# A change to a kernel

A Trainium2 kernel in raw Bass for eight cores. Each change is traced through the code before it is run; then its result is given, and at the end why.

## The inputs

From the reference program:

~~~python
kernel_name = 'mk_adj_resnorm_d1_adj_256_2a7fae'
_drawn_inputs = setup_inputs
def setup_inputs(seed: int = 0):
    np.random.seed(seed)
    _w = jnp.asarray
    def _rec_inputs():
        import jax
        import jax.numpy as jnp
        _gk = jax.random.key(seed)
        x = -0.0005207 + 1.001 * jax.random.normal(jax.random.fold_in(_gk, 1), (8, 2048, 256), jnp.float32)
        _w = (1.0 + jnp.arange(2048, dtype=jnp.float32)) ** -0.5
        _w = _w / _w.mean()
        _pij = jnp.clip(0.0078125 * _w[:, None] * _w[None, :], 0.0, 1.0)
        _a = jax.random.uniform(jax.random.fold_in(_gk, 2), (8, 2048, 2048)) < _pij
        adj = _a.astype(jnp.int32)
        return x, adj
    x, adj = _rec_inputs()
    def _L0_gnn_setup():
        import jax, jax.numpy as jnp
        import numpy as np
        B, N, D = (8, 1024, 256)
        H, HO = (4, 64)
        T = 5
        NEG = -1000000000.0
        EPS = 1e-06
        key = jax.random.key(seed)
        ks = jax.random.split(key, 6)
        nodes_embed = jax.random.normal(ks[0], (B, N, D), dtype=jnp.float32)
        node_adj = jax.random.randint(ks[1], (B, N, N), 0, T + 1)
        W = jax.random.normal(ks[2], (H, D, HO), dtype=jnp.float32) * (1.0 / np.sqrt(D))
        a_src = jax.random.normal(ks[3], (H, T, HO), dtype=jnp.float32) * 0.1
        a_dst = jax.random.normal(ks[4], (H, T, HO), dtype=jnp.float32) * 0.1
        bias = jnp.zeros((H, HO), dtype=jnp.float32)
        ln_gamma = jnp.ones((H, HO), dtype=jnp.float32)
        ln_beta = jnp.zeros((H, HO), dtype=jnp.float32)
        return {'nodes_embed': nodes_embed, 'node_adj': node_adj, 'W': W, 'a_src': a_src, 'a_dst': a_dst, 'bias': bias, 'ln_gamma': ln_gamma, 'ln_beta': ln_beta}
    _L0_gnn_all = _L0_gnn_setup()
    _L0_gnn_in = {k: v for k, v in _L0_gnn_all.items() if k in ('W', 'a_src', 'a_dst', 'bias', 'ln_gamma', 'ln_beta', )}
    del _L0_gnn_all
    return {
        "x": x,
        "adj": adj,
        "L0_gnn_W": _L0_gnn_in["W"],
        "L0_gnn_a_src": _L0_gnn_in["a_src"],
        "L0_gnn_a_dst": _L0_gnn_in["a_dst"],
        "L0_gnn_bias": _L0_gnn_in["bias"],
        "L0_gnn_ln_gamma": _L0_gnn_in["ln_gamma"],
        "L0_gnn_ln_beta": _L0_gnn_in["ln_beta"],
    }
def setup_inputs(seed=0):
    import zlib
    import numpy as np
    out = dict(_drawn_inputs(seed))
    spreads = {'L0_gnn_bias': (0.0, 0.1), 'L0_gnn_ln_gamma': (1.0, 0.2), 'L0_gnn_ln_beta': (0.0, 0.1)}
    factors = {}
    for name, (base, spread) in spreads.items():
        noise = np.random.default_rng([zlib.crc32(name.encode()), seed]).standard_normal(out[name].shape)
        drawn = base * np.exp(spread * noise) if base else spread * noise
        out[name] = jnp.asarray(drawn.astype(out[name].dtype))
    for name, factor in factors.items():
        out[name] = (out[name] * factor).astype(out[name].dtype)
    return out
~~~

## The kernel

This version passes the check below. Parts that the changes do not touch are left out, as marked.

~~~python
import numpy as np
from contextlib import ExitStack
import concourse.bass as bass
from concourse import mybir
F32 = mybir.dt.float32
F16 = mybir.dt.float16
BF16 = mybir.dt.bfloat16
F8 = mybir.dt.float8e4
U32 = mybir.dt.uint32
I32 = mybir.dt.int32
ALU = mybir.AluOpType
ACT = mybir.ActivationFunctionType
AX = mybir.AxisListType
CORES = 8
P = 128
EDGE4 = 0x38383838
NOT_EDGE4 = 0xC7C7C7C7
BIG = 2.0 ** 100
QUANTUM = 1.5 * 2.0 ** -40
SCALE = 4096.0
TINY = 2.0 ** -90
SLOPE = 0.01
EPS_HEAD = 1e-6
EPS_OUT = 1e-5
NEG = -1e9
SPAN_LIMIT = 11.0
LOW_LIMIT = 60.0
SIZE_LIMIT = 1e6
H_LIMIT = 15.9
HALVES = 2
WARM_BEATS = 80
ORDER = [(half, h) for half in range(2) for h in range(4)]
FEATURE_ORDER = list(range(8, 16)) + list(range(8))
OPERAND_ORDER = (0, 2, 1, 3)
MASK_SLOTS = 4
UNIT_STEPS = 28
OUT_STEPS = 4
FIRST_STORES = 16 * 4
class Steps:
    def __init__(self, sem):
        self.sem, self.base, self.n = sem, 0, 0
    def rebase(self, base):
        self.base, self.n = base, 0
    def chain(self, eng, ins):
        ins.then_inc(self.sem, 1)
        self.n += 1
        eng.wait_ge(self.sem, self.base + self.n)
def wait(eng, sem, value):
    if value > 0:
        eng.wait_ge(sem, value)
def adj_resnorm(nc, x, adj, x_cols, adj_cols, w, w_rows, w_cols, a_cols, a_src, a_dst, bias, gamma, beta, out):
    with nc.sbuf_tensor("flag", [1, 1], I32) as flag, nc.semaphore("y_out") as stored:
        fast_pass(nc, flag, stored, x, x_cols, adj_cols, w_rows, w_cols, a_cols, bias, gamma, beta, out)
        general_pass(nc, flag, stored, x, adj, w, a_src, a_dst, bias, gamma, beta, out)
def fast_pass(nc, flag, y_out, x, x_cols, adj_cols, w_rows, w_cols, a_cols, bias, gamma, beta, out):
    _, N, D = x.shape
    H, HO = gamma.shape
    KB = D // P
    TILES = N // P
    Q = TILES // 4
    HALF = N // HALVES
    HT = HALF // P
    UNITS = HALVES * H
    E1 = HO + 1
    SC = 2 * H
    WE = D + SC
    assert (N, D, H, HO) == (2048, 256, 4, 64) and TILES * SC == P
    TAIL = [(0, 4), (4, 4)]
    ctx = ExitStack()
    with ctx:
        def sb(name, shape, dt=F32):
            return ctx.enter_context(nc.sbuf_tensor(name, shape, dt))
        def sem(name):
            return ctx.enter_context(nc.semaphore(name))
        Mt = sb("Mt", [P, HALVES, Q, HALF, 4], F8)
        Gm = sb("Gm", [P, MASK_SLOTS, HALF, 4], F8)
        Lm = sb("Lm", [P, MASK_SLOTS, HALF, 4], F8)
        Us = sb("Us", [P, Q, HALF, 4], F8)
        Xh = [sb(f"Xh{i}", [P, TILES, 4 * E1], F16) for i in range(H)]
        sB = sb("sB", [P, H, HALF])
        hx = sb("hx", [P, TILES, H, E1])
        xT = sb("xT", [P, Q, KB, 512])
        xr = xT[:].rearrange("p q k i -> p (q k i)").rearrange("p (t d) -> p t d", d=D)
        low = sb("low", [P, HT, E1])
        Tt = sb("Tt", [P, TILES // 2, E1])
        We = sb("We", [P, KB, WE])
        wc = sb("wc", [P, H // 2, D])
        aa = sb("aa", [P, H // 2, 2])
        ac = sb("ac", [P, H // 2, 4])
        ones = sb("ones", [P, P], BF16)
        ident = sb("ident", [P, P])
        rowsS = sb("rowsS", [P, P])
        dd = sb("dd", [P, H, TILES])
        sm = sb("sm", [P, H, TILES])
        hf = sb("hf", [P, H, E1])
        hpart = sb("hpart", [P, H, E1], BF16)
        hs = sb("hs", [P, H, E1], BF16)
        gammaB = sb("gammaB", [P, D])
        betaB = sb("betaB", [P, D])
        biasB = sb("biasB", [P, D])
        sd = sb("sd", [P, H, 2, TILES])
        dpos = sb("dpos", [P, H, TILES])
        Bx = sb("Bx", [P, 2, H, TILES])
        rowf = sb("rowf", [P, H, TILES])
        pm = sb("pm", [P, 2 * SC])
        mx = sb("mx", [2 * SC, 1])
        mmb = sb("mmb", [P, 2 * SC])
        rd = sb("rd", [P, HT])
        st = sb("st", [P, HT, 6])
        mv1 = sb("mv1", [P, UNITS, HT, 2])
        rs1 = sb("rs1", [P, UNITS, HT])
        st2 = sb("st2", [P, HT, 12])
        mv = sb("mv", [P, HT, 2])
        mvt = sb("mvt", [P, HT, 2])
        mvh = sb("mvh", [P, HT, 2])
        rs2 = sb("rs2", [P, HT])
        rst = sb("rst", [P, HT])
        rsh = sb("rsh", [P, HT])
        nmr = sb("nmr", [P, 2, HT])
        epsH = sb("epsH", [P, 1])
        epsO = sb("epsO", [P, 1])
        primed = sb("primed", [P, 1])
        xpart = sb("xpart", [P, KB, Q])
        xtot = sb("xtot", [P, KB])
        place = sb("place", [P, 3])
        seen = sb("seen", [P, HALF], U32)
        viol = sb("viol", [P, 4])
        guard = sb("guard", [P, 16])
        acc = ctx.enter_context(nc.psum_tensor("acc", [P, 8, 512], F32))
        tiles = acc[:].rearrange("p b (t e) -> p (b t) e", t=2)
        SPREAD, MISC = 4, 6
        rows_d = nc.dram_tensor("score_rows", [P, P], F32).ap()
        w_in = sem("w_in")
        we_in = sem("we_in")
        a_in = sem("a_in")
        const_in = sem("const_in")
        x_in = [sem(f"x_in{j}") for j in range(Q)]
        adj_in = [sem(f"adj_in{m}") for m in range(HALVES * Q)]
        rows_out = sem("rows_out")
        sB_in = [sem(f"sB_in{n}") for n in range(UNITS)]
        xr_in = [sem(f"xr_in{i}") for i in range(HALVES)]
        made = sem("made")
# ... lines 143 to 159 left out
        mx_spread = sem("mx_spread")
        sd_turned = sem("sd_turned")
        rows_set = sem("rows_set")
        mean_full = sem("mean_full")
        hs_done = sem("hs_done")
        dd_done = sem("dd_done")
        exp_done = sem("exp_done")
        bx_done = sem("bx_done")
        x_prep0 = sem("x_prep0")
        x_prep = sem("x_prep")
        u_done = sem("u_done")
        gl_done = sem("gl_done")
        used = sem("used")
        acc_free = sem("acc_free")
        var1 = sem("var1")
        std1 = sem("std1")
        ln1 = sem("ln1")
        res = sem("res")
        var2 = sem("var2")
        std2 = sem("std2")
        varh = sem("varh")
        stdh = sem("stdh")
        vart = sem("vart")
        stdt = sem("stdt")
        nm_done = sem("nm_done")
        y_done = sem("y_done")
        y_last = sem("y_last")
        v_step = sem("v_step")
        p_step = sem("p_step")
        flag_in = sem("flag_in")
        flag_sum = sem("flag_sum")
        flag_set = sem("flag_set")
        def words(t, i, w):
            return t[:, i:i + w].rearrange("p w i c -> p (w i c)").bitcast(U32)
        def edge_words(m, w=1):
            return words(Mt[:, m // Q], m % Q, w)
        def rows_of(t):
            return t[0].rearrange("(t p) d -> p t d", p=P)
        block = ctx.enter_context(nc.Block())
        @block.sync
        def _(sp):
            sp.dma_start(aa[:], a_cols.rearrange("i e g s -> (i e) g s")).then_inc(a_in, 16)
            for j in range(2):
                sp.dma_start(xT[:, j], x_cols[j]).then_inc(x_in[j], 16)
            sp.dma_start(We[:, :, 0:D], w_rows).then_inc(we_in, 16)
            for j in range(2, Q):
                sp.dma_start(xT[:, j], x_cols[j]).then_inc(x_in[j], 16)
            for dst, src in ((biasB, bias), (gammaB, gamma), (betaB, beta)):
                sp.dma_start(dst[:], src.rearrange("(o h) e -> o (h e)", o=1).to_broadcast([P, D])).then_inc(const_in, 16)
            sp.wait_ge(rows_set, 1)
            sp.dma_start(rows_d, rowsS[:]).then_inc(rows_out, 16)
            sp.wait_ge(rows_out, 16)
            flat = rows_d.rearrange("(h s t) p -> h s (t p)", h=H, s=2)
            def load_scores(n):
                half, h = ORDER[n]
                if n >= H:
                    sp.wait_ge(u_done, 4 * (n - H) + 4)
                src = flat[h, 0:1, half * HALF:(half + 1) * HALF]
                sp.dma_start(sB[:, h, :], src.to_broadcast([P, HALF])).then_inc(sB_in[n], 16)
            for n in range(2, H):
                load_scores(n)
            sp.wait_ge(h_full, TILES)
            sp.wait_ge(sB_full, 4)
            sp.wait_ge(x_summed, Q)
            for half in range(HALVES):
                sp.wait_ge(adj_in[2 * half + 5], 16)
                sp.dma_start(xr[:, half * HT:(half + 1) * HT, :], rows_of(x)[:, half * HT:(half + 1) * HT, :]
                             ).then_inc(xr_in[half], 16)
            for n in range(H, UNITS):
                load_scores(n)
            def store(ready, value, t0, nt):
                sp.wait_ge(ready, value)
                sp.dma_start(rows_of(out)[:, t0:t0 + nt, :], xr[:, t0:t0 + nt, :]).then_inc(y_out, 16)
            store(y_done, 1, 0, HT)
            store(y_done, 2, HT, 4)
            store(y_last, 1, HT + 4, 2)
            store(y_last, 2, HT + 6, 2)
        @block.gpsimd
        def _(pool):
            ps = Steps(p_step)
            G = nc.gpsimd
            def chain(ins):
                ps.chain(pool, ins)
            chain(G.memset(ident[:], 0.0))
            G.affine_select(out=ident[:], in_=ident[:], compare_op=ALU.not_equal, fill=1.0,
                            base=0, pattern=[[-1, P]], channel_multiplier=1).then_inc(made, 1)
            pool.wait_ge(made, 1)
            def load_edges(m):
                pool.dma_start(Mt[:, m // Q, m % Q], adj_cols[m]).then_inc(adj_in[m], 16)
            def operands(h, j, t0, nt):
                ts = slice(t0, t0 + nt)
                t = Tt[:, 0:nt]
                hi, lo = Xh[h][:, ts, 2 * E1 * j:2 * E1 * j + E1], Xh[h][:, ts, 2 * E1 * j + E1:2 * E1 * (j + 1)]
                factors = Bx[:, j, h, ts].unsqueeze(2).to_broadcast([P, nt, E1])
                chain(G.tensor_tensor(t, hx[:, ts, h, :], factors, ALU.mult))
                chain(G.tensor_scalar(hi, t, 1.0, 0.0, ALU.mult, ALU.add))
                return G.tensor_tensor(lo, t, hi, ALU.subtract)
            def residual_in(half):
                pool.wait_ge(xr_in[half], 16)
                for t in range(half * HT, (half + 1) * HT, 2):
                    v = xr[:, t:t + 2, :]
                    chain(G.tensor_tensor(v, v, betaB[:].unsqueeze(1).to_broadcast([P, 2, D]), ALU.add))
            def head_apply(n):
                half, h = ORDER[n]
                shape = [P, HT, HO]
                pool.wait_ge(ln1, n + 1)
                v = hx[:, half * HT:(half + 1) * HT, h, 0:HO]
                y = xr[:, half * HT:(half + 1) * HT, h * HO:(h + 1) * HO]
                chain(G.tensor_tensor(v, v, mv1[:, n, :, 0:1].to_broadcast(shape), ALU.subtract))
                chain(G.tensor_tensor(v, v, rs1[:, n].unsqueeze(2).to_broadcast(shape), ALU.mult))
                chain(G.tensor_tensor(v, v, gammaB[:, h * HO:(h + 1) * HO].unsqueeze(1).to_broadcast(shape), ALU.mult))
                G.tensor_tensor(y, y, v, ALU.add).then_inc(res, 1)
            pool.wait_ge(x_in[2], 16)
            for m in range(4):
                load_edges(m)
            pool.wait_ge(bx_done, 1)
            for i, q in enumerate(OPERAND_ORDER):
                pool.wait_ge(h_out, FEATURE_ORDER.index(4 * q + 3) + 1)
                chain(operands(0, 0, 4 * q, 4))
                operands(0, 1, 4 * q, 4).then_inc(x_prep0, 1)
                pool.wait_ge(x_prep0, i + 1)
            for h in range(1, H):
                for g in range(2):
                    if h < 3:
                        load_edges(2 + 2 * h + g)
                    chain(operands(h, 0, 8 * g, 8))
                    operands(h, 1, 8 * g, 8).then_inc(x_prep, 1)
                    pool.wait_ge(x_prep, 2 * (h - 1) + g + 1)
            pool.wait_ge(const_in, 16 * 3)
            residual_in(0)
            for n in range(4):
                head_apply(n)
            residual_in(1)
            for n in range(4, UNITS - 1):
                head_apply(n)
        @block.scalar
        def _(act):
            act.dma_start(wc[:], w_cols).then_inc(w_in, 16)
            def sum_features(j):
                act.wait_ge(x_in[j], 16)
                junk = Gm[:, j].rearrange("p i c -> p (i c)").bitcast(F32).rearrange("p (k i) -> p k i", k=KB)
                for kb in range(KB):
                    last = nc.scalar.activation(junk[:, kb], xT[:, j, kb, :], ACT.Copy,
                                                accum_out=xpart[:, kb, j:j + 1])
                last.then_inc(x_summed, 1)
            def compare(n, q):
                h, k = ORDER[n][1], 4 * n + q
                if n == 0:
                    act.wait_ge(d_done, q + 1)
                if q == 0:
                    if n < 2:
                        act.wait_ge(sB_set, 2 * n + 2)
                    else:
                        act.wait_ge(sB_in[n], 16)
                wait(act, gl_done, k - 3)
                for c in range(4):
                    last = nc.scalar.activation(Us[:, q, :, c], sB[:, h, :], ACT.Relu,
                                                bias=dpos[:, h, 4 * q + c:4 * q + c + 1], scale=BIG, saturate=False)
                last.then_inc(u_done, 1)
            def deviation(src, dst, src_sem, dst_sem, value, eps):
                act.wait_ge(src_sem, value)
                nc.scalar.activation(dst, src, ACT.Sqrt, bias=eps[:, 0:1], scale=1.0).then_inc(dst_sem, 1)
            def head_deviation(n):
                deviation(mv1[:, n, :, 1], rs1[:, n], var1, std1, n + 1, epsH)
            def normalise(half, t0, nt, rs, value):
                act.wait_ge(nm_done, value)
                for t in range(t0, t0 + nt):
                    v = xr[:, half * HT + t, :]
                    last = nc.scalar.activation(v, v, ACT.Identity, bias=nmr[:, half, t:t + 1], scale=rs[:, t:t + 1])
                last.then_inc(y_done, 1)
            act.wait_ge(dset, 1)
            nc.scalar.activation(primed[:], epsH[:], ACT.Exp)
            for j in range(Q - 1):
                sum_features(j)
            for n in range(UNITS):
                for q in range(Q):
                    compare(n, q)
                    if (n, q) == (0, 0):
                        sum_features(Q - 1)
                    if (n, q) == (0, 2):
                        act.wait_ge(dd_done, 1)
                        for dst, src, scale in ((Bx[:, 0], dd[:], 1.0), (Bx[:, 1], dd[:], SLOPE), (rowf[:], sm[:], SLOPE - 1.0)):
                            nc.scalar.activation(dst, src, ACT.Exp, scale=scale).then_inc(exp_done, 1)
                    if 2 <= n < 7 and q == 3:
                        head_deviation(n - 2)
                    if (n, q) == (7, 2):
                        head_deviation(5)
                        deviation(mv[:, :, 1], rs2[:], var2, std2, 1, epsO)
            head_deviation(6)
            normalise(0, 0, HT, rs2, 1)
            for g, (t0, nt) in enumerate(TAIL):
                deviation(mvh[:, t0:t0 + nt, 1], rsh[:, t0:t0 + nt], varh, stdh, g + 1, epsH)
                deviation(mvt[:, t0:t0 + nt, 1], rst[:, t0:t0 + nt], vart, stdt, g + 1, epsO)
                if g == 0:
                    normalise(1, t0, nt, rst, 2)
        @block.tensor
        def _(pe):
            pe.wait_ge(ones_set, 1)
            for _ in range(WARM_BEATS):
                nc.tensor.matmul(acc[:, MISC + 1, 0:P], ones[:], ones[:], start=True, stop=True)
            pe.wait_ge(w_in, 16)
            pe.wait_ge(ac_set, 2)
            for kb in range(KB):
                for g in range(H // 2):
                    at = SC * kb + 4 * g
                    last = nc.tensor.matmul(acc[:, MISC, at:at + 4], wc[:, g, kb * P:(kb + 1) * P], ac[:, g, :],
                                            start=True, stop=True)
            last.then_inc(ws_full, 1)
            pe.wait_ge(ws_done, 1)
            def spread_scores(h, c):
                pe.wait_ge(x_in[c], 16)
                for kb in range(KB):
                    w = We[:, kb, D + 2 * h:D + 2 * h + 1].to_broadcast([P, P])
                    last = nc.tensor.matmul(acc[:, SPREAD + c, :], w, xT[:, c, kb, :], start=(kb == 0), stop=(kb == KB - 1))
                last.then_inc(sB_full, 1)
            def scores(q):
                pe.wait_ge(x_in[q], 16)
                for c in range(4):
                    for kb in range(KB):
                        last = nc.tensor.matmul(acc[:, MISC + q % 2, c * SC:(c + 1) * SC], xT[:, q, kb, c * P:(c + 1) * P],
                                                We[:, kb, D:WE], start=(kb == 0), stop=(kb == KB - 1))
                last.then_inc(s_full, 1)
            def project(i):
                t = FEATURE_ORDER[i]
                cols = WE if t >= HT else D
                wait(pe, h_out, i - 3)
                pe.wait_ge(x_in[t // 4], 16)
                for kb in range(KB):
                    last = nc.tensor.matmul(acc[:, i % 4, 0:cols], xT[:, t // 4, kb, t % 4 * P:(t % 4 + 1) * P],
                                            We[:, kb, 0:cols], start=(kb == 0), stop=(kb == KB - 1))
                last.then_inc(h_full, 1)
# ... lines 391 to 402 left out
            pe.wait_ge(mx_done, 1)
            nc.tensor.matmul(acc[:, MISC, 256:256 + 2 * SC], mx[:].to_broadcast([2 * SC, P]), ident[0:2 * SC, 0:2 * SC],
                             start=True, stop=True).then_inc(mx_spread, 1)
            project(10)
# ... lines 407 to 412 left out
            for kb in range(KB):
                last = nc.tensor.matmul(acc[:, MISC + 1, 0:D], xtot[:, kb:kb + 1].to_broadcast([P, P]), We[:, kb, 0:D],
                                        start=(kb == 0), stop=(kb == KB - 1))
            last.then_inc(mean_full, 1)
# ... lines 417 to 420 left out
            def sums(n, q):
                h, k = ORDER[n][1], 4 * n + q
                pe.wait_ge(gl_done, k + 1)
                if n == 0:
                    pe.wait_ge(x_prep0, max(OPERAND_ORDER.index(i) for i in range(q + 1)) + 1)
# ... lines 426 to 429 left out
                if q == 0:
                    wait(pe, acc_free, n - 1)
                for t in range(HT):
                    to = tiles[:, 8 * (n % 2) + t]
                    for c in range(4):
                        upper, lower = (m[:, k % MASK_SLOTS, t * P:(t + 1) * P, c] for m in (Gm, Lm))
                        v = Xh[h][:, 4 * q + c]
                        first = q == 0 and c == 0 and t % 2 == 0
                        nc.tensor.matmul(to[:, 0:E1], upper, v[:, 0:E1], start=first, stop=False, skip_group_check=True)
                        nc.tensor.matmul(to[:, 0:E1], upper, v[:, E1:2 * E1], start=False, stop=False, skip_group_check=True)
                        nc.tensor.matmul(to[:, E1:2 * E1], lower, v[:, 2 * E1:3 * E1], start=False, stop=False,
                                         skip_group_check=True)
                        last = nc.tensor.matmul(to[:, E1:2 * E1], lower, v[:, 3 * E1:4 * E1], start=False,
                                                stop=(q == Q - 1 and c == 3), skip_group_check=True)
                    if q == Q - 1:
                        last = nc.tensor.matmul(to[:, 0:E1], ones[:], hs[:, h, :], start=False, stop=True, skip_group_check=True)
                    if t % 4 == 3:
                        last.then_inc(used, 1)
            for n in range(UNITS):
                for q in range(Q):
                    sums(n, q)
            pe.wait_ge(flag_in, 1)
            pe.wait_ge(acc_free, UNITS - 1)
            nc.tensor.matmul(acc[0:1, 0, 0:1], guard[:, 0:1], guard[:, 1:2], start=True, stop=True).then_inc(flag_sum, 1)
        @block.vector
        def _(dve):
            vs = Steps(v_step)
            V = nc.vector
            def chain(ins):
                vs.chain(dve, ins)
            def take_scores(q):
                dve.wait_ge(s_full, q + 1)
                src = acc[:, MISC + q % 2, 0:4 * SC].rearrange("p (t h s) -> p h s t", t=4, h=H)
                V.tensor_scalar(sd[:, :, :, 4 * q:4 * q + 4], src, QUANTUM, QUANTUM, ALU.add, ALU.subtract).then_inc(s_out, 1)
                dve.wait_ge(s_out, q + 1)
                positions(q)
            def take_spread(h):
                for c in range(2):
                    dve.wait_ge(sB_full, 2 * h + c + 1)
                    V.tensor_scalar(sB[:, h, 512 * c:512 * (c + 1)], acc[:, SPREAD + c, :], QUANTUM, QUANTUM,
                                    ALU.add, ALU.subtract).then_inc(sB_set, 1)
            def positions(q):
                V.tensor_scalar(dpos[:, :, 4 * q:4 * q + 4], sd[:, :, 1, 4 * q:4 * q + 4], BIG, None, ALU.mult).then_inc(d_done, 1)
            def take_features(i):
                t = FEATURE_ORDER[i]
                dve.wait_ge(h_full, i + 1)
                last = V.tensor_copy(hx[:, t, :, 0:HO], acc[:, i % 4, 0:D].rearrange("p (h e) -> p h e", h=H))
                if t >= HT:
                    last = V.tensor_scalar(sd[:, :, :, t], acc[:, i % 4, D:WE].rearrange("p (h s) -> p h s", s=2), QUANTUM, QUANTUM,
                                           ALU.add, ALU.subtract)
                last.then_inc(h_out, 1)
            def masks(n, q, w=2):
                m, k = ORDER[n][0] * Q + q, 4 * n + q
                slot = k % MASK_SLOTS
                for i in range(w):
                    dve.wait_ge(adj_in[m + i], 16)
                wait(dve, used, 2 * (k + w - 1 - MASK_SLOTS) + 2)
                dve.wait_ge(u_done, k + w)
                u = words(Us, q, w)
                V.tensor_tensor(words(Gm, slot, w), u, edge_words(m, w), ALU.bitwise_and)
                V.scalar_tensor_tensor(words(Lm, slot, w), u, 0xFFFFFFFF, edge_words(m, w), ALU.bitwise_xor,
                                       ALU.bitwise_and).then_inc(gl_done, w)
            def look(m):
                chain(V.tensor_tensor(seen[:], edge_words(0) if m == 1 else seen[:], edge_words(m), ALU.bitwise_or))
            def evacuate(n, t0, nt):
                half, h = ORDER[n]
                a = tiles[:, 8 * (n % 2) + t0:8 * (n % 2) + t0 + nt]
                factors = rowf[:, h, half * HT + t0:half * HT + t0 + nt].unsqueeze(2).to_broadcast([P, nt, E1])
                w = low[:, t0:t0 + nt]
                dve.wait_ge(used, 8 * n + 6 + (t0 + nt) // 4)
                chain(V.tensor_tensor(w, a[:, :, E1:2 * E1], factors, ALU.mult))
                chain(V.tensor_tensor(a[:, :, 0:E1], a[:, :, 0:E1], w, ALU.add))
            def finish(n, t0, nt):
                half, h = ORDER[n]
                a = tiles[:, 8 * (n % 2) + t0:8 * (n % 2) + t0 + nt]
                v, r = a[:, :, 0:HO], rd[:, t0:t0 + nt]
                chain(V.reciprocal(r, a[:, :, HO]))
                chain(V.tensor_tensor(v, v, r.unsqueeze(2).to_broadcast([P, nt, HO]), ALU.mult))
                chain(V.tensor_tensor(v, v, biasB[:, h * HO:(h + 1) * HO].unsqueeze(1).to_broadcast([P, nt, HO]), ALU.add))
                dst = hx[:, half * HT + t0:half * HT + t0 + nt, h, 0:HO]
                last = V.scalar_tensor_tensor(dst, v, 0.0, dst, ALU.max, ALU.add)
                if n < UNITS - 1:
                    last.then_inc(acc_free, 1)
                    dve.wait_ge(acc_free, n + 1)
                else:
                    chain(last)
            def unit(n):
                evacuate(n, 0, HT)
                if n == 0:
                    dve.wait_ge(const_in, 16 * 3)
                finish(n, 0, HT)
            def head_stats(n):
                half, h = ORDER[n]
                for t in range(HT):
                    last = V.bn_stats(st[:, t, :], hx[:, half * HT + t, h, 0:HO])
                chain(last)
                for t in range(HT):
                    last = V.bn_aggr(mv1[:, n, t, :], st[:, t, :])
                last.then_inc(var1, 1)
            def head_factors(n):
                dve.wait_ge(std1, n + 1)
                V.reciprocal(rs1[:, n], rs1[:, n]).then_inc(ln1, 1)
            def out_stats(half, t0, nt, i, cols):
                for t in range(t0, t0 + nt):
                    last = V.bn_stats(st2[:, t, 6 * i:6 * i + 6], xr[:, half * HT + t, cols])
                chain(last)
            def out_variance(t0, nt, parts, m, var_sem, value):
                for t in range(t0, t0 + nt):
                    last = V.bn_aggr(m[:, t, :], st2[:, t, 0:6 * parts])
                last.then_inc(var_sem, 1)
                dve.wait_ge(var_sem, value)
            def out_factors(half, t0, nt, m, rs, std_sem, value):
                dve.wait_ge(std_sem, value)
                r = rs[:, t0:t0 + nt]
                chain(V.reciprocal(r, r))
                V.scalar_tensor_tensor(nmr[:, half, t0:t0 + nt], m[:, t0:t0 + nt, 0], -1.0, r, ALU.mult, ALU.mult
                                       ).then_inc(nm_done, 1)
            def largest(i, t0, nt):
                V.tensor_reduce(guard[:, 12 + i:13 + i], hx[:, t0:t0 + nt, :, 0:HO], AX.XYZ, ALU.max, apply_absolute_value=True)
            def mean_places():
                dve.wait_ge(made, 1)
                V.tensor_scalar(place[:, 0:1], ident[:, 1:2], ident[:, 2:3], -1.0, ALU.add, ALU.mult)
                V.tensor_scalar(place[:, 1:2], ident[:, 2:3], -1.0, None, ALU.mult)
                chain(V.tensor_tensor(place[:, 2:3], ident[:, 0:1], ident[:, 1:2], ALU.add))
                chain(V.tensor_tensor(place[:, 2:3], place[:, 2:3], ident[:, 2:3], ALU.add))
            def mean_first():
                dve.wait_ge(mean_full, 1)
                chain(V.tensor_scalar(hf[:, :, 0:HO], acc[:, MISC + 1, 0:D].rearrange("p (h e) -> p h e", h=H), TINY, None, ALU.mult))
                chain(V.tensor_copy(hpart[:], hf[:]))
            def mean_rest(i):
                chain(V.scalar_tensor_tensor(hf[:], hpart[:], place[:, i:i + 1], hf[:], ALU.mult, ALU.add))
                if i == 0:
                    chain(V.tensor_copy(hpart[:], hf[:]))
                else:
                    V.tensor_scalar(hs[:], hf[:], place[:, 2:3], None, ALU.mult).then_inc(hs_done, 1)
            def score_guard():
                V.tensor_tensor(guard[:, 4:8], mmb[:, 1:SC:2], mmb[:, SC + 1:2 * SC:2], ALU.add)
                chain(V.tensor_tensor(guard[:, 8:12], mmb[:, SC:2 * SC:2], mmb[:, 1:SC:2], ALU.subtract))
                V.tensor_reduce(viol[:, 3:4], guard[:, 12:15], AX.X, ALU.max)
                V.tensor_reduce(viol[:, 0:1], guard[:, 4:8], AX.X, ALU.max)
                V.tensor_reduce(viol[:, 1:2], guard[:, 8:12], AX.X, ALU.max)
                chain(V.tensor_reduce(viol[:, 2:3], mmb[:], AX.X, ALU.max))
                for i, limit in enumerate((SPAN_LIMIT, LOW_LIMIT, SIZE_LIMIT, H_LIMIT)):
                    last = V.tensor_scalar(viol[:, i:i + 1], viol[:, i:i + 1], limit, None, ALU.is_gt)
                chain(last)
            def edge_guard():
                chain(V.tensor_scalar(seen[:], seen[:], NOT_EDGE4, None, ALU.bitwise_and))
                chain(V.tensor_reduce(guard[:, 3:4], seen[:], AX.X, ALU.max))
                chain(V.tensor_scalar(guard[:, 3:4], guard[:, 3:4], 0.0, None, ALU.is_gt))
                chain(V.tensor_reduce(guard[:, 0:1], viol[:], AX.X, ALU.max))
                V.tensor_tensor(guard[:, 0:1], guard[:, 0:1], guard[:, 3:4], ALU.max).then_inc(flag_in, 1)
# ... lines 581 to 600 left out
                take_features(i)
            dve.wait_ge(h_out, 4)
            positions(2)
            dve.wait_ge(x_summed, Q)
            V.tensor_reduce(xtot[:], xpart[:], AX.X, ALU.add).then_inc(xtot_done, 1)
            dve.wait_ge(xtot_done, 1)
            take_features(4)
            take_features(5)
            masks(0, 0, 1)
            take_features(6)
            take_features(7)
            dve.wait_ge(h_out, 8)
            positions(3)
            view = sd[:].rearrange("p h s t -> p (h s) t")
            V.tensor_reduce(pm[:, 0:SC], view, AX.X, ALU.max)
            V.tensor_reduce(pm[:, SC:2 * SC], view, AX.X, ALU.min, negate=True).then_inc(pm_done, 1)
            take_features(8)
            dve.wait_ge(pm_turned, 1)
            V.tensor_reduce(mx[:], acc[0:2 * SC, MISC, 0:P], AX.X, ALU.max).then_inc(mx_done, 1)
            dve.wait_ge(sd_turned, 1)
            V.tensor_copy(rowsS[:], acc[:, MISC + 1, 0:P]).then_inc(rows_set, 1)
            take_features(9)
            dve.wait_ge(mx_spread, 1)
            chain(V.tensor_copy(mmb[:], acc[:, MISC, 256:256 + 2 * SC]))
            top = mmb[:, 1:SC:2].unsqueeze(2).to_broadcast([P, H, TILES])
            V.tensor_tensor(dd[:], sd[:, :, 1, :], top, ALU.subtract)
            V.tensor_tensor(sm[:], sd[:, :, 0, :], top, ALU.add).then_inc(dd_done, 1)
            take_features(10)
            dve.wait_ge(exp_done, 2)
            V.tensor_scalar(Bx[:], Bx[:], SCALE, None, ALU.mult).then_inc(bx_done, 1)
            take_features(11)
            masks(0, 1, 1)
            take_spread(1)
            take_features(12)
            mean_first()
            take_features(13)
            mean_rest(0)
            take_features(14)
            mean_rest(1)
            take_features(15)
            masks(0, 2, 1)
            masks(0, 3, 1)
            dve.wait_ge(h_out, TILES)
            largest(0, 0, 4)
            largest(1, 4, 4)
            largest(2, HT, HT)
            dve.wait_ge(exp_done, 3)
            for n in range(1, UNITS):
                if n >= 3:
                    head_factors(n - 3)
                masks(n, 0)
                if n == 1:
                    look(1)
                if n == 2:
                    score_guard()
                if n == 3:
                    look(2)
                if n == 4:
                    look(4)
                if n == 5:
                    look(6)
                if n == 7:
                    head_factors(5)
                    unit(6)
                    head_stats(6)
                masks(n, 2)
                if n < 7:
                    unit(n - 1)
                    head_stats(n - 1)
                if n == 3:
                    look(3)
                if n == 4:
                    look(5)
                if n == 5:
                    look(7)
                    edge_guard()
                if n == 6:
                    dve.wait_ge(res, 4)
                    out_stats(0, 0, HT, 0, slice(0, D))
                    out_variance(0, HT, 1, mv, var2, 1)
            head_factors(6)
            n, h = UNITS - 1, H - 1
            out_factors(0, 0, HT, mv, rs2, std2, 1)
            dve.wait_ge(res, 7)
            out_stats(1, 0, HT, 0, slice(0, h * HO))
            g_last = gammaB[:, h * HO:(h + 1) * HO]
            for g, (t0, nt) in enumerate(TAIL):
                ts = range(t0, t0 + nt)
                evacuate(n, t0, nt)
                finish(n, t0, nt)
                for t in ts:
                    last = V.bn_stats(st[:, t, :], hx[:, HT + t, h, 0:HO])
                chain(last)
                for t in ts:
                    last = V.bn_aggr(mvh[:, t, :], st[:, t, :])
                last.then_inc(varh, 1)
                dve.wait_ge(varh, g + 1)
                for t in ts:
                    v = hx[:, HT + t, h, 0:HO]
                    last = V.scalar_tensor_tensor(v, v, mvh[:, t, 0:1], g_last, ALU.subtract, ALU.mult)
                chain(last)
                dve.wait_ge(stdh, g + 1)
                chain(V.reciprocal(rsh[:, t0:t0 + nt], rsh[:, t0:t0 + nt]))
                for t in ts:
                    y = xr[:, HT + t, h * HO:(h + 1) * HO]
                    last = V.scalar_tensor_tensor(y, hx[:, HT + t, h, 0:HO], rsh[:, t:t + 1], y, ALU.mult, ALU.add)
                chain(last)
                out_stats(1, t0, nt, 1, slice(h * HO, D))
                out_variance(t0, nt, 2, mvt, vart, g + 1)
                out_factors(1, t0, nt, mvt, rst, stdt, g + 1)
            dve.wait_ge(nm_done, 1 + len(TAIL))
            for t in ts:
                v = xr[:, HT + t, :]
                last = V.tensor_scalar(v, v, rst[:, t:t + 1], nmr[:, 1, t:t + 1], ALU.mult, ALU.add)
                if t % 2 == 1:
                    last.then_inc(y_last, 1)
            dve.wait_ge(flag_sum, 1)
            V.tensor_copy(flag[:], acc[0:1, 0, 0:1]).then_inc(flag_set, 1)
def general_pass(nc, flag, stored, x, adj, w, a_src, a_dst, bias, gamma, beta, out):
    NB, N, D = x.shape
    H, _, HO = w.shape
    TY = a_src.shape[1]
    KB = D // P
    TILES = N // P
    ES = 2 * TY
    SC = H * ES
    ctx = ExitStack()
    with ctx:
        def sb(name, shape, dt=F32):
            return ctx.enter_context(nc.sbuf_tensor("g_" + name, shape, dt))
        def psum(name, shape):
            return ctx.enter_context(nc.psum_tensor("g_" + name, shape, F32))
        def sem(name):
            return ctx.enter_context(nc.semaphore("g_" + name))
# ... lines 735 to 769 left out
        rows_d = nc.dram_tensor("all_score_rows", [SC, N], F32).ap()
        const_in, x_in, adj_in, ed_in, xr_in = (sem(n) for n in ("const_in", "x_in", "adj_in", "ed_in", "xr_in"))
        rows_out, y_out = sem("rows_out"), sem("y_out")
        made = sem("made")
# ... lines 774 to 793 left out
        def settled(eng):
            eng.sem_inc(settled_at, 1)
        def tile_of(t, b, r):
            return t[b, r * P:(r + 1) * P]
        def units(b, unit):
            for h in range(H):
                for r in range(TILES):
                    unit(b * (H * TILES) + (r + h * TILES), h, r)
        block = ctx.enter_context(nc.Block())
        @block.sync
        def _(sp):
            with sp.If(sp.value_load(flag[0:1, 0:1]) != 0):
# ... lines 806 to 809 left out
                for h in range(H):
                    for s, a in enumerate((a_src, a_dst)):
                        at = h * ES + s * TY
                        sp.dma_start(aa[at:at + TY, :], a[h]).then_inc(const_in, 16)
                for dst, src in ((gammaB, gamma), (betaB, beta), (biasB, bias)):
                    sp.dma_start(dst[:], src.rearrange("(o h) e -> o (h e)", o=1).to_broadcast([P, D])
                                 ).then_inc(const_in, 16)
                sp.sem_inc(rows_free, 1)
                for b in range(NB):
# ... lines 819 to 827 left out
                    for h in range(H):
                        sp.wait_ge(w_done, b * (H * TILES) + (h * TILES + 1))
                        src = rows_d[h * ES + TY:(h + 1) * ES].rearrange("(o t) n -> o (t n)", o=1)
                        sp.dma_start(dB[:].rearrange("p t n -> p (t n)"), src.to_broadcast([P, TY * N])).then_inc(ed_in, 16)
                        for r in range(TILES):
                            sp.wait_ge(adj_taken, b * (H * TILES) + (r + h * TILES) + 1)
                            settled(sp)
                            sp.dma_start(adjI[:], tile_of(adj, b, r)).then_inc(adj_in, 16)
                    for r in range(TILES):
                        v = b * TILES + r
# ... lines 838 to 858 left out
                def rstd(index, src_sem, dst_sem):
                    pool.wait_ge(src_sem, index + 1)
                    nc.gpsimd.tensor_tensor(rs[:], vv[:], mhalf[:], ALU.pow).then_inc(dst_sem, 1)
# ... lines 862 to 866 left out
        @block.scalar
        def _(act):
            with act.If(act.value_load(flag[0:1, 0:1]) != 0):
                act.wait_ge(stored, FIRST_STORES)
                def unit(u, h, r):
                    act.wait_ge(w_done, u + 2)
                    nc.scalar.activation(prob[:], wt[:], ACT.Exp, bias=nmax[:, 0:1], scale=1.0,
                                         accum_out=den[:, 0:1]).then_inc(p_done, 1)
                    act.wait_ge(pt_full, u + 1)
                    nc.scalar.copy(probT[:], tr[:].rearrange("p b i -> p (b i)")).then_inc(pt_out, 1)
                for b in range(NB):
                    units(b, unit)
            act.nop()
        @block.tensor
        def _(pe):
# ... lines 882 to 914 left out
                def unit(u, h, r):
                    pe.wait_ge(p_done, u + 1)
                    for t in range(TILES):
                        last = nc.tensor.transpose(tr[:, t // 4, t % 4 * P:(t % 4 + 1) * P], prob[:, t * P:(t + 1) * P], ident[:])
                    last.then_inc(pt_full, 1)
                    pe.wait_ge(pt_out, u + 1)
                    for t in range(TILES):
                        last = nc.tensor.matmul(ao[:, 0:HO], probT[:, t * P:(t + 1) * P], hx[:, t, h, :],
                                                start=(t == 0), stop=(t == TILES - 1))
                    last.then_inc(o_full, 1)
# ... lines 925 to 931 left out
        def _(dve):
            V = nc.vector
            with dve.If(dve.value_load(flag[0:1, 0:1]) != 0):
# ... lines 935 to 942 left out
                def norm(s, t, width, eps, index, var_sem, rs_sem):
                    s.chain(dve, V.bn_stats(st[:], t[:]))
                    settled(dve)
                    s.chain(dve, V.bn_aggr(mv[:], st[:]))
                    V.tensor_scalar(vv[:], mv[:, 1:2], eps, None, ALU.add).then_inc(var_sem, 1)
                    dve.wait_ge(rs_sem, index + 1)
                    s.chain(dve, V.tensor_scalar(t[:], t[:], mv[:, 0:1], rs[:, 0:1], ALU.subtract, ALU.mult))
                def unit(s, u, h, r):
                    dve.wait_ge(adj_in, (u + 1) * 16)
                    V.tensor_copy(adjF[:], adjI[:]).then_inc(adj_taken, 1)
                    s.chain(dve, V.tensor_copy(es[:], sc[:, bass.ds(r, 1), h * ES:h * ES + TY].rearrange("p o t -> p (o t)")))
                    dve.wait_ge(adj_taken, u + 2)
                    for t in range(TY):
                        to = wt if t == 0 else part
                        s.chain(dve, V.tensor_scalar(part[:], dB[:, t, :], es[:, t:t + 1], None, ALU.add))
                        s.chain(dve, V.scalar_tensor_tensor(to[:], adjF[:], t + 1.0, part[:], ALU.is_equal, ALU.mult))
                        if t:
                            s.chain(dve, V.tensor_tensor(wt[:], wt[:], part[:], ALU.add))
                    s.chain(dve, V.scalar_tensor_tensor(wt[:], wt[:], SLOPE, wt[:], ALU.mult, ALU.max))
                    s.chain(dve, V.tensor_scalar(part[:], adjF[:], 0.0, NEG, ALU.is_equal, ALU.mult))
                    s.chain(dve, V.tensor_tensor(wt[:], wt[:], part[:], ALU.add))
                    V.tensor_reduce(nmax[:], wt[:], AX.X, ALU.max, negate=True).then_inc(w_done, 1)
                    dve.wait_ge(o_full, u + 1)
                    s.chain(dve, V.reciprocal(den[:], den[:]))
                    s.chain(dve, V.tensor_scalar(o[:], ao[:, 0:HO], den[:, 0:1], None, ALU.mult))
                    s.chain(dve, V.tensor_tensor(o[:], o[:], biasB[:, h * HO:(h + 1) * HO], ALU.add))
                    s.chain(dve, V.tensor_scalar(o[:], o[:], 0.0, None, ALU.max))
                    own = hx[:, bass.ds(r, 1), h, :].rearrange("p o e -> p (o e)")
                    s.chain(dve, V.tensor_tensor(o[:], o[:], own, ALU.add))
                    norm(s, o, HO, EPS_HEAD, u, var_done, rs_done)
                    s.chain(dve, V.tensor_tensor(o[:], o[:], gammaB[:, h * HO:(h + 1) * HO], ALU.mult))
                    dst = ho[:, bass.ds(r, 1), h * HO:(h + 1) * HO].rearrange("p o e -> p (o e)")
                    s.chain(dve, V.tensor_tensor(dst, o[:], betaB[:, h * HO:(h + 1) * HO], ALU.add))
                    assert s.n == UNIT_STEPS, s.n
# ... lines 977 to 1008 left out
def build_program(nc, shapes):
    args = [nc.dram_tensor(name, shape, dt, kind="ExternalInput").ap() for name, (shape, dt) in shapes.items()]
    out = nc.dram_tensor("out", shapes["x"][0], F32, kind="ExternalOutput").ap()
    adj_resnorm(nc, *args, out)
def kernel(x, adj, L0_gnn_W, L0_gnn_a_src, L0_gnn_a_dst, L0_gnn_bias, L0_gnn_ln_gamma, L0_gnn_ln_beta):
# ... lines 1014 to 1016 left out
    _, N, D = x.shape
    H, _, HO = w.shape
    KB, HALF = D // P, N // HALVES
    Q = N // (4 * P)
    x_cols = x.reshape(CORES, Q, 512, KB, P).transpose(0, 1, 4, 3, 2)
    adj_cols = adj.reshape(CORES, HALVES, HALF, Q, 4, P).transpose(0, 1, 3, 5, 2, 4).reshape(CORES, HALVES * Q, P, HALF, 4)
    whole = {"w": w, "w_rows": w.reshape(H, KB, P, HO).transpose(2, 1, 0, 3).reshape(P, KB, D),
             "w_cols": w.reshape(H // 2, 2, D, HO).transpose(1, 3, 0, 2).reshape(P, H // 2, D),
# ... lines 1025 to 1036 left out
~~~

## The check

Each version is built for the chip and then run in the instruction-level simulator with its race detector on. The run must end, and the outputs must be finite and agree with the reference within bounds. A version can fail by a data race, a semaphore race, a deadlock, NaN or inf, wrong values, a read of memory that it has not written, or a refusal by the build. The simulator fills memory that was never written with NaN and refuses most reads of bytes that still belong to an earlier tile. The race detector takes semaphore waits and drains, with what follows from them, as order. Queue order serves between TensorE's matmuls and transposes, except in the row-tile case below; on another engine it does not order a compute instruction's write after an earlier compute instruction's read, whatever the distance. It also counts as data races, when nothing orders them, two engines on one PSUM bank and 32-partition quadrant, reads included; two matmuls from different row tiles of one tiling mode into one bank and quadrant; and two Pool instructions in which different Q7 cores both read or both write the same 16 partitions, the cores being counted from each operand's start partition. A wait on an engine's compute instruction covers its earlier compute instructions. Most reads of SBUF or PSUM bytes last written under another tensor's name are refused, padding included.

## Change 1, to the kernel above

~~~diff
--- before.py
+++ after.py
@@ -32,7 +32,9 @@
 ORDER = [(half, h) for half in range(2) for h in range(4)]
 FEATURE_ORDER = list(range(8, 16)) + list(range(8))
 OPERAND_ORDER = (0, 2, 1, 3)
-MASK_SLOTS = 4
+MASK_SLOTS = 6
+U_SLOTS = 4
+SCORE_ROWS = 3
 UNIT_STEPS = 28
 OUT_STEPS = 4
 FIRST_STORES = 16 * 4
@@ -75,9 +77,9 @@
         Mt = sb("Mt", [P, HALVES, Q, HALF, 4], F8)
         Gm = sb("Gm", [P, MASK_SLOTS, HALF, 4], F8)
         Lm = sb("Lm", [P, MASK_SLOTS, HALF, 4], F8)
-        Us = sb("Us", [P, Q, HALF, 4], F8)
+        Us = sb("Us", [P, U_SLOTS, HALF, 4], F8)
         Xh = [sb(f"Xh{i}", [P, TILES, 4 * E1], F16) for i in range(H)]
-        sB = sb("sB", [P, H, HALF])
+        sB = sb("sB", [P, SCORE_ROWS, HALF])
         hx = sb("hx", [P, TILES, H, E1])
         xT = sb("xT", [P, Q, KB, 512])
         xr = xT[:].rearrange("p q k i -> p (q k i)").rearrange("p (t d) -> p t d", d=D)
@@ -212,12 +214,12 @@
             flat = rows_d.rearrange("(h s t) p -> h s (t p)", h=H, s=2)
             def load_scores(n):
                 half, h = ORDER[n]
-                if n >= H:
-                    sp.wait_ge(u_done, 4 * (n - H) + 4)
+                if n >= SCORE_ROWS:
+                    sp.wait_ge(u_done, 4 * (n - SCORE_ROWS) + 4)
                 src = flat[h, 0:1, half * HALF:(half + 1) * HALF]
-                sp.dma_start(sB[:, h, :], src.to_broadcast([P, HALF])).then_inc(sB_in[n], 16)
-            for n in range(2, H):
-                load_scores(n)
+                sp.dma_start(sB[:, n % SCORE_ROWS, :], src.to_broadcast([P, HALF])).then_inc(sB_in[n], 16)
+            load_scores(2)
+            load_scores(3)
             sp.wait_ge(h_full, TILES)
             sp.wait_ge(sB_full, 4)
             sp.wait_ge(x_summed, Q)
@@ -225,7 +227,8 @@
                 sp.wait_ge(adj_in[2 * half + 5], 16)
                 sp.dma_start(xr[:, half * HT:(half + 1) * HT, :], rows_of(x)[:, half * HT:(half + 1) * HT, :]
                              ).then_inc(xr_in[half], 16)
-            for n in range(H, UNITS):
+                load_scores(4 + half)
+            for n in range(6, UNITS):
                 load_scores(n)
             def store(ready, value, t0, nt):
                 sp.wait_ge(ready, value)
@@ -311,9 +314,9 @@
                         act.wait_ge(sB_set, 2 * n + 2)
                     else:
                         act.wait_ge(sB_in[n], 16)
-                wait(act, gl_done, k - 3)
+                wait(act, gl_done, k + 1 - U_SLOTS)
                 for c in range(4):
-                    last = nc.scalar.activation(Us[:, q, :, c], sB[:, h, :], ACT.Relu,
+                    last = nc.scalar.activation(Us[:, q, :, c], sB[:, n % SCORE_ROWS, :], ACT.Relu,
                                                 bias=dpos[:, h, 4 * q + c:4 * q + c + 1], scale=BIG, saturate=False)
                 last.then_inc(u_done, 1)
             def deviation(src, dst, src_sem, dst_sem, value, eps):
@@ -490,6 +493,7 @@
                 V.scalar_tensor_tensor(words(Lm, slot, w), u, 0xFFFFFFFF, edge_words(m, w), ALU.bitwise_xor,
                                        ALU.bitwise_and).then_inc(gl_done, w)
             def look(m):
+                dve.wait_ge(adj_in[m], 16)
                 chain(V.tensor_tensor(seen[:], edge_words(0) if m == 1 else seen[:], edge_words(m), ALU.bitwise_or))
             def evacuate(n, t0, nt):
                 half, h = ORDER[n]
@@ -653,11 +657,10 @@
                     look(1)
                 if n == 2:
                     score_guard()
+                    look(2)
                 if n == 3:
-                    look(2)
+                    look(4)
                 if n == 4:
-                    look(4)
-                if n == 5:
                     look(6)
                 if n == 7:
                     head_factors(5)
@@ -667,11 +670,11 @@
                 if n < 7:
                     unit(n - 1)
                     head_stats(n - 1)
+                if n == 2:
+                    look(3)
                 if n == 3:
-                    look(3)
+                    look(5)
                 if n == 4:
-                    look(5)
-                if n == 5:
                     look(7)
                     edge_guard()
                 if n == 6:
~~~

### Trace

**Step 1. The hunks in order.**
- Constants: `MASK_SLOTS` goes from 4 to 6; `U_SLOTS = 4` and `SCORE_ROWS = 3` are new.
- Allocation: `Gm` and `Lm` grow to 6 slots, `Us` keeps 4, and `sB` shrinks from 4 rows to 3.
- `load_scores`: the row becomes `n % SCORE_ROWS` and the `u_done` threshold changes; loads 2 and 3 are issued explicitly.
- Sync loop: loads 4 and 5 are interleaved with the two `xr` loads; 6 and 7 follow.
- `compare`: the `gl_done` threshold is rewritten and the `sB` row is `n % SCORE_ROWS`.
- `look`: gains a wait on `adj_in[m]`.
- Vector loop: looks 2 to 7 and `edge_guard` move one unit earlier.

**Step 2. SBUF space.** A slot of `Gm` or `Lm` is 1024*4 = 4096 bytes per partition, so four new slots add 16384. `sB` loses 4096, so the net growth is 12288. Does it fit?

The large tensors are `Mt` 32768, `Gm` 24576, `Lm` 24576, `Us` 16384, four `Xh` 33280, `sB` 12288, `hx` 16640 and `xT` 16384, together 176896. `low` and `Tt` add 4160, `We` 2112, `wc` 2048 and `seen` 4096, giving 189312. The remaining small tensors come to about 10.5 KB, so the total is near 199850. The Trainium skill's SBUF page gives about 208 KiB usable, 212992. About 13000 bytes remain, more than 5 KiB.

**Step 3. Mask slots.** `slot = k % MASK_SLOTS`, and `words(Gm, slot, w)` covers `slot` and `slot+1` when w is 2. Can a pair run off the end? Pairs start at even k, so slots are 0, 2 or 4 and the last pair is 4, 5. Unit 0 uses w = 1 with slots 0 to 3.

The reuse wait is `used >= 2*(k + w - 1 - 6) + 2`, and `sums` adds 2 to `used` per k.
- `masks(1,0)`: k = 4, 5, value 0, no wait. Slots 4 and 5 are fresh.
- `masks(1,2)`: k = 6, 7, slots 0, 1, waits for 4. That is the sums of k = 0 and 1, the previous readers.
- `masks(4,0)`: k = 16, 17, slots 4, 5, waits for 24, covering k = 10 and 11.
- `masks(7,2)`: k = 30, 31, slots 0, 1, waits for 52, covering k = 24 and 25.

The reader indexes `k % MASK_SLOTS` after `gl_done >= k + 1`. Writer and reader agree on every slot.

**Step 4. The scratch use of Gm.** `sum_features(j)` writes `Gm[:, j]` for j = 0 to 3 on the scalar engine. Could it overlap the mask writes? The vector engine passes `dve.wait_ge(x_summed, Q)` before `masks(0, 0, 1)`. That covers all four scratch slots; slots 4 and 5 are never scratch. `masks` writes both halves of a slot before its `gl_done`, so no unwritten byte is read.

**Step 5. Us.** `wait(act, gl_done, k + 1 - U_SLOTS)` equals k - 3. Slot q was last read by the masks of k - 4, which are complete when `gl_done` reaches k - 3. For k = 4 the value is 1; for k = 31 it is 28. Keeping `U_SLOTS` apart from `MASK_SLOTS` matters: `Us` is indexed by q, which has period 4. The value is exact for `Us`.

**Step 6. sB rows.** `take_spread(h)` writes `sB[:, h]`; its printed call is h = 1, while the place of h = 0 is left out. Units 0 and 1 read rows 0 and 1, which matches, after `sB_set` 2 and 4. Later rows:
- n = 2, row 2: no earlier user, no wait.
- n = 3, row 0: waits `u_done >= 4`, all four compares of unit 0.
- n = 4, row 1: waits 8, unit 1.
- n = 5, row 2: waits 12, unit 2.
- n = 6, row 0: waits 16; n = 7, row 1: waits 20.

The increment hangs on the last of four activations of each compare, and the check takes a wait on an instruction as covering the earlier ones. The vector writes of rows 0 and 1 precede those compares through `sB_set`. Each load has its own `sB_in[n]`, which its compare awaits. The overwrite is ordered after the last read in every case.

**Step 7. Does the new blocking on the sync queue close a cycle?** `load_scores(3)` now holds the queue until `u_done` is 4. Everything unit 0 needs must have been issued earlier. `xT`, `We` and the constants are already issued, as is the row table; the edges are loaded by Pool.

Compare (0,3) needs `d_done` 4, from `positions(3)` after `h_out` 8. Before it the vector queue has `masks(0, 0, 1)`, needing `adj_in[0]` and `u_done` 1. Between compares 2 and 3 the scalar engine waits `dd_done`, reached after `mx_spread` and `take_features(9)`. None of the printed waits on that path needs a later sync instruction. Some tensor-engine lines here are left out.

Next come `h_full` 16, `sB_full` 4, `x_summed` 4 and `adj_in[5]`. Pool issues edges 4 and 5 at h = 1, and 6 and 7 at h = 2, before `residual_in(0)` waits `xr_in[0]`. So Pool does not wait on the sync queue before supplying them.

Load 4 needs `u_done` 8: compare (1,3) needs `gl_done` 4, the unit 0 masks. Load 5 needs 12: compare (2,3) needs `gl_done` 8, hence `masks(1,2)`, hence `used` 4 from unit 0's sums. Those need operands and masks, not `xr` half 1. Load 6 needs 16 and load 7 needs 20, through compares of units 3 and 4, whose rows were loaded before. The chain always points backward.

**Step 8. The xr alias.** `xr` shares the bytes of `xT`. The first `xr` load still follows `h_full`, `sB_full` and `x_summed` in the sync queue, and the second is only later. Does delaying half 1 starve Pool? `residual_in(1)` comes after `head_apply(3)`, which needs `ln1` 4, given by `head_factors(3)` at n = 6. Load 4, ahead of the half 1 load, needs only unit 1's compares, so nothing loops back.

**Step 9. The moved looks.** The order is now 1, 2, 3, 4, 5, 6, 7, each chained on `seen`, with m = 1 starting from edges 0 and 1. Look 4 at n = 3 precedes `masks(4, 0)`, which was the first printed vector wait on `adj_in[4]`; could it read an unlanded tile? The added `dve.wait_ge(adj_in[m], 16)` closes that for looks 4 and 5. For 6 at n = 4, before `masks(4, 2)`, the same line serves. Edge word 0 was awaited by `masks(0, 0, 1)`. Pool supplies edges 4 and 5 independently of vector unit 3, so no wait cycle follows.

**Step 10. The guard.** `edge_guard` now ends n = 4, after look 7, so all eight tiles are in `seen`. It reads `viol`, whose four columns `score_guard` finished at n = 2 with a chained step. `flag_in` is still incremented once, and the tensor engine awaits 1 at its end. `Steps` counts its own increments, so moving chained instructions leaves every threshold consistent.

**Step 11. Weighing.** No printed line leaves a shared row, slot or tile unordered, and values keep their indices. The riskiest new access is the load of n = 3 into row 0 of `sB`; `sp.wait_ge(u_done, 4 * (n - SCORE_ROWS) + 4)` closes it. Next is look 4 before the masks of unit 4, closed by its own wait. The version is expected to pass.

Verdict before the run: it passes the check (chance of passing: 93 in 100).

### Result

The version passed the check. It also gave the right result on a Trainium2 chip.

## Why change 1 passed

A near version failed with a data race:

~~~text
RaceCondition: Single-core race (core 0)
READ(Mt) without proper synchronization with prior op WRITE(Mt) that updates adj_in4 to 16, but this READ only waited on adj_in4 >= 0. The prior op is SDMA packets on SWDGE queue 0 (qPoolDynamic) engines 0,1,2,3,4,5,6,7,8,9,10,11,12,13,14,15 (#4 on engine 0).
Prior Instruction I-156 :  PL DMACopy wait:S[x_prep0]>=4 out=[dt.float8e4@Mt_set+16384:[[32768, 128], [1, 4096]]] in=[dt.int32@adj_cols_set+2097152:[[4096, 128], [1, 4096]]] queue=qPoolDynamic mode=Copy oob_is_err=True cce_op=AluOpType.bypass single_packet=False ant_dge_precooked=False  update:S[adj_in4]+=16
[cut]
~~~

From that version to this one:

~~~diff
--- before.py
+++ after.py
@@ -494,4 +494,5 @@
                                        ALU.bitwise_and).then_inc(gl_done, w)
             def look(m):
+                dve.wait_ge(adj_in[m], 16)
                 chain(V.tensor_tensor(seen[:], edge_words(0) if m == 1 else seen[:], edge_words(m), ALU.bitwise_or))
             def evacuate(n, t0, nt):
~~~

The likeliest break is the move of `look(4)` and `look(5)` from unit 4 to unit 3. `look(m)` reads `edge_words(m)`, that is `Mt` bytes filled by a Pool-queue DMA that increments `adj_in[m]`.

In the kernel before the change, `masks(4, 0)` came first and its loop `dve.wait_ge(adj_in[m + i], 16)` covered tiles 4 and 5. After the move, `look(4)` runs at n = 3, ahead of that wait. `look(6)` likewise runs before `masks(4, 2)`, which awaits `adj_in[6]` and `adj_in[7]`. The only protection is the added `dve.wait_ge(adj_in[m], 16)`.

The near version lacks exactly that line. Its message names the write I-156 into `Mt_set+16384`, four tiles of 4096 bytes in, which is tile 4, with `adj_in4`, and a READ that waited only on `adj_in4 >= 0`. The READ's instruction is cut, but the printed readers of tile 4 are `masks`, which waits, and `look(4)`, and the one line that removes the fault sits in `look`; so the reader is `look(4)`.

The rule comes from the message and the Trainium skill's DMA page: the data has landed only when the full 16 has arrived on the completion semaphore. Other engines' progress did not order this read.

The rotated rows hold too. `4 * (n - SCORE_ROWS) + 4` makes load 3 await `u_done` 4, all four compares of unit 0, before it overwrites row 0.

The trace in hindsight. The forecast was right, and by the real cause: step 9 asked whether look 4 could read a tile that had not landed and closed it with the added wait. Step 7's sentence that Pool does not wait on the sync queue holds only for the loads after the new block: Pool awaits `x_in[2]`, an early sync load, before its first edge. Recounted: the `used` thresholds 4, 24 and 52, the `gl_done` values 1 and 28, the `u_done` thresholds 4 to 20 and the SBUF sum of 189312 bytes all hold. Step 7 rested partly on left-out tensor-engine lines, and step 6 on the unseen place of the h = 0 spread; the pass settles both for the simulator, and for the chip the reported correct run is separate evidence. Step 11 ranked the `sB` load first and look 4 second; the near run shows that look 4 does fail without its wait, while `sB` without its wait is not run.

To carry over. When a read of a DMA-filled tile is moved earlier in an engine's program, check whether its wait on the tile's completion semaphore was supplied by a later-placed neighbour, as `masks(4, 0)` did for `look(4)`, and whether the read now carries that wait itself.
